# A change to a kernel

A Trainium2 kernel in raw Bass. Each change is traced through the code before it is run; then its result is given, and at the end why.

## The inputs

From the reference program:

~~~python
kernel_name = 'mk_vit_tower_d1_tok_img1024_r4_d2c3ae'
~~~

The reference program's inputs, by name, type and shape:

~~~text
x: float32 [16, 3, 96, 96]
L0_tok_W1: float32 [768, 256]
L0_tok_b1: float32 [256]
L0_tok_W2: float32 [256, 256]
L0_tok_b2: float32 [256]
L0_attn_w_norm_in: float32 [256]
L0_attn_w_norm_out: float32 [256]
L0_attn_router_w1: float32 [256, 128]
L0_attn_router_w2: float32 [128, 3]
L0_attn_router_b2: float32 [3]
L0_attn_ttt_w1: float32 [256, 64]
L0_attn_ttt_b1: float32 [64]
L0_attn_ttt_w2: float32 [64, 32]
L0_attn_ttt_b2: float32 [32]
L0_attn_lambdas: float32 [8]
L0_attn_slr_wq1: float32 [256, 32]
L0_attn_slr_wq2: float32 [256, 32]
L0_attn_slr_wk1: float32 [256, 32]
L0_attn_slr_wk2: float32 [256, 32]
L0_attn_slr_wv: float32 [256, 32]
L0_attn_slr_wo: float32 [32, 256]
L0_attn_slr_lam: float32 []
L0_attn_landmarks: float32 [64, 256]
L0_attn_mix_w: float32 [512, 256]
L0_attn_bus_compress: float32 [256, 128]
L0_attn_bus_expand: float32 [128, 256]
L0_attn_bus_publish: float32 [128, 128]
L0_ffn_W_fc: float32 [1024, 256]
L0_ffn_W_proj: float32 [256, 1024]
~~~

## The kernel

This version passes the check below. Parts that the changes do not touch are left out, as marked.

~~~python
from contextlib import ExitStack
import numpy as np
import concourse.bass as bass
from concourse import mybir
ALU = mybir.AluOpType
ACT = mybir.ActivationFunctionType
F32 = mybir.dt.float32
F32R = mybir.dt.float32r
AX = mybir.AxisListType
P = 128
D = 256
DF = D // P
B = 16
GRID = 6
S = GRID * GRID
T = B * S
PATCH = 16
KP = 3 * PATCH * PATCH // P
DH = 32
SLOTS = 64
BUS = 128
F = 1024
MF = F // P
PAIR = 2 * S
NPAIR = B // 2
HALF = 64
HEADS = 8
EPS_LN = 1e-5
EPS_RMS = 1.1920929e-07
BETA, THRESHOLD, NUM_STEPS = 0.9, 1.0, 5
G_IMAGES = (10, 6)
G_TILES = (3, 2)
G_FIRST = (0, G_IMAGES[0])
G_TOKENS = tuple(n * S for n in G_IMAGES)
G_AT = (0, G_TOKENS[0])
NG = len(G_IMAGES)
NB = max(G_IMAGES)
NT = sum(G_TILES)
GT = max(G_TOKENS)
TILES = [(g, G_AT[g] + j * (G_TOKENS[g] // G_TILES[g]), G_TOKENS[g] // G_TILES[g])
         for g in range(NG) for j in range(G_TILES[g])]
TILES_OF = [[t for t, tile in enumerate(TILES) if tile[0] == g] for g in range(NG)]
PAIRS_OF = [range(G_FIRST[g] // 2, (G_FIRST[g] + G_IMAGES[g]) // 2) for g in range(NG)]
NBUF = 3
WARM = 8
WC = 512
# ... lines 47 to 82 left out
def build(nc, v_d, pw0_d, pw1_d, a_d, b_d, c_d, f_d, p_d, out_d):
    thresholds = spike_thresholds()
    ctx = ExitStack()
    with ctx:
        def sb(name, shape, dtype=F32):
            return ctx.enter_context(nc.sbuf_tensor(name, shape, dtype))
# ... lines 89 to 106 left out
        wf = pw[:, 0:DF * F]
        wp = pw[:, DF * F:DF * F + MF * D]
        wf_hi, wf_lo = sb("wf_hi", [P, DF * F], F32R), sb("wf_lo", [P, DF * F], F32R)
        wp_hi, wp_lo = sb("wp_hi", [P, MF * D], F32R), sb("wp_lo", [P, MF * D], F32R)
        w2 = wa[:, W2_AT:B2_AT].rearrange("p (k n) -> p k n", k=DF)
        b2 = wa[:, B2_AT:PACK_A]
        b1, w_in, lam = vec[:, 0:2], vec[:, 2:4], vec[:, 4:6]
# ... lines 114 to 120 left out
        mix = wc[:, 0:BUS_AT].rearrange("p (k n) -> p k n", k=2 * DF)
        compress_t = wc[:, BUS_AT:BUS_AT + D]
        publish_t = wc[:, BUS_AT + D:BUS_AT + D + BUS]
        expand = wc[:, BUS_AT + D + BUS:PACK_C]
# ... lines 125 to 131 stand in the diff
        var_scale = sb("var_scale", [P, 2])
        var_shift = sb("var_shift", [P, 2])
        lam_scan = sb("lam_scan", [P, DF, GT])
        one_minus_lam = sb("one_minus_lam", [P, DF])
# ... lines 136 to 181 left out
        arc_p = sb("arc_p", [B, SLOTS])
        comb = sb("comb", [SLOTS + DH, T])
        ssm = sb("ssm", [P, DF, T])
        sqj = sb("sqj", [P, D])
        ssq = sb("ssq", [P, NT])
        rve = sb("rve", [P, NT])
        rr = sb("rr", [P, NT])
# ... lines 189 to 195 stand in the diff
        ve2 = sb("ve2", [P, NT])
        rs2 = sb("rs2", [P, NT])
        yhat = rms
        f_hi, f_lo = sb("f_hi", [P, DF, T], F32R), sb("f_lo", [P, DF, T], F32R)
        relu = sb("relu", [P, NBUF, GT])
        square = sb("square", [P, NBUF, GT])
        count, result = xhat, a
# ... lines 203 to 217 stand in the diff
        ps_r = bank[5][:, 0:DF * B].rearrange("p (f b) -> p f b", f=DF)
        ps_hid = bank[5][:, 64:64 + B]
        ps_lg = bank[5][:, 128:128 + 3 * B].rearrange("p (j b) -> p j b", j=3)
        ps_arc = bank[4][0:B, 0:SLOTS]
        ps_arct = bank[4][0:SLOTS, 64:64 + B]
        PT = [[(0, PAIRS_OF[0][0:3]), (1, PAIRS_OF[0][3:])], [(1, PAIRS_OF[1])]]
        def ps_pt(b, n):
            return bank[b][0:PAIR, 0:n * P].rearrange("p (j q) -> p j q", j=n)
        def ps_c(g):
            return bank[(7, 4)[g]][SLOTS:SLOTS + DH, 0:G_TOKENS[g]]
        O_AT = [(2, 0), (2, D), (3, 0), (6, 0), (6, D)]
# ... lines 229 to 232 left out
        def ps_o(t):
            b_, at = O_AT[t]
            return bank[b_][:, at:at + D]
        def ps_x(t):
            return bank[X_BANKS[t]][:, 0:D]
        def ps_m(g, f):
            return bank[5][:, f * NB:f * NB + G_IMAGES[g]]
        def ps_row(g):
            return bank[5][0:G_IMAGES[g], D:2 * D]
        def ps_yt(t):
            return bank[YT_BANKS[t]][:, 0:D].rearrange("p (f n) -> p f n", f=DF)
        def ps_f(i):
# ... lines 245 to 260 stand in the diff
        s = {n: sem(n) for n in names}
        pw0_in = [sem(f"pw0_in{k}") for k in range(KP)]
        pw1_in = [sem(f"pw1_in{h}") for h in range(2)]
        K1 = KP // 2
        G1 = KP * W0
# ... lines 266 to 288 left out
        def _(pool):
# ... lines 290 to 305 left out
            g_.affine_select(out=ident[:, :], in_=ident[:, :], compare_op=ALU.not_equal, fill=1.0,
                             base=0, pattern=[[-1, P]], channel_multiplier=1).then_inc(s["const_ready"], 1)
            for g in range(NG):
                t_, n_ = TILES_OF[g][0], TILES[TILES_OF[g][0]][2]
                part = image_sum[:, t_:t_ + G_TILES[g], :]
                g_.affine_select(out=part, in_=part, compare_op=ALU.is_ge, fill=0.0, base=G_AT[g],
                                 pattern=[[n_, G_TILES[g]], [-S, B]],
                                 channel_multiplier=1).then_inc(s["const_zero"], 1)
            g_.affine_select(out=image_row[:, :], in_=image_row[:, :], compare_op=ALU.is_ge, fill=0.0,
                             base=0, pattern=[[1, GT]], channel_multiplier=-S).then_inc(s["const_zero"], 1)
            pool.wait_ge(s["const_zero"], 6)
            for g in range(NG):
                t_, n_ = TILES_OF[g][0], TILES[TILES_OF[g][0]][2]
                part = image_sum[:, t_:t_ + G_TILES[g], :]
                g_.affine_select(out=part, in_=part, compare_op=ALU.is_ge, fill=0.0, base=S - 1 - G_AT[g],
# ... lines 321 to 342 stand in the diff
                g_.tensor_tensor(rs[0:n, t, :], ve[0:n, t, :], minus_half[0:n, :], ALU.pow).then_inc(s["rs_ready"], 1)
            def rms_power(t):
                n = TILES[t][2]
                pool.wait_ge(s["rve_ready"], t + 1)
                g_.tensor_tensor(rr[0:n, t:t + 1], rve[0:n, t:t + 1], minus_half[0:n, 0:1],
                                 ALU.pow).then_inc(s["rr_ready"], 1)
            def add_residual(t):
                n = TILES[t][2]
                pool.wait_ge(s["out2_ready"], t + 1)
                g_.tensor_tensor(h1p[0:n, t, :], out2[0:n, t, :], h0[0:n, t, :], ALU.add).then_inc(s["h1p_ready"], 1)
# ... lines 353 to 357 left out
            def low_part(w, hi, lo, c, hi_ready, lo_ready):
                pool.wait_ge(hi_ready, c + 1)
                at = slice(c * WC, (c + 1) * WC)
                g_.tensor_tensor(lo[:, at], w[:, at], hi[:, at].bitcast(F32), ALU.subtract).then_inc(lo_ready, 1)
            def wf_low(c):
                low_part(wf, wf_hi, wf_lo, c, s["wfhi_ready"], s["wflo_ready"])
            def wp_low(c):
                low_part(wp, wp_hi, wp_lo, c, s["wphi_ready"], s["wplo_ready"])
            def hid_low(i):
                g, m = divmod(i, MF)
                pool.wait_ge(s["square_ready"], i + 1)
                pool.wait_ge(s["hidhi_ready"], i + 1)
# ... lines 370 to 376 stand in the diff
                g_.tensor_copy(rw2_b[:, j, :], rw2[:, j:j + 1].to_broadcast([P, P])).then_inc(s["rw2b_ready"], 1)
            pool.wait_ge(s["c_in"], 16)
            pool.wait_ge(s["lam_ready"], 2 * DF + 1)
            for f in range(DF):
                g_.tensor_scalar(mix_ssm[:, f, :], mix[:, f, :], one_minus_lam[:, f:f + 1], None,
# ... lines 382 to 404 stand in the diff
        @block.scalar
        def _(act):
            e = nc.scalar
            act.dma_start(vec[:, :], v_d).then_inc(s["v_in"], 16)
            act.wait_ge(s["warm_ready"], 2)
            e.activation(loaded[:, 0:1], loaded[:, 1:2], ACT.Silu)
            for k in range(KP):
                act.wait_ge(pw0_in[k], 16)
                e.activation(pw_hi[:, k * W0:(k + 1) * W0], pw[:, k * W0:(k + 1) * W0],
                             ACT.Copy).then_inc(s["pwhi_ready"], 1)
# ... lines 415 to 419 left out
            def silu(g):
                for m in range(DF):
                    act.wait_ge(s["z_ready"], g * DF + m + 1)
                    e.activation(hidden[:, m, group_span(g)], ps_z(g, m), ACT.Silu,
                                 bias=b1[:, m:m + 1]).then_inc(s["hidden_ready"], 1)
            def normed(t):
                n = TILES[t][2]
                act.wait_ge(s["nm_ready"], t + 1)
                e.activation(xhat[0:n, t, :], h0[0:n, t, :], ACT.Identity, bias=nm[0:n, t, 1:2],
                             scale=rs[0:n, t, 1:2]).then_inc(s["xhat_ready"], 1)
            def layernorm(t):
                n = TILES[t][2]
                e.activation(a[0:n, t, :], h0[0:n, t, :], ACT.Identity, bias=nm[0:n, t, 0:1],
                             scale=rs[0:n, t, 0:1]).then_inc(s["a_ready"], 1)
            def take_xt(t):
                _, t0, n = TILES[t]
                act.wait_ge(s["xt_ready"], t + 1)
                e.activation(xT[:, 0, t0:t0 + n], ps_xt(t, 0)[:, 0:n], ACT.Copy,
                             scale=w_in[:, 0:1]).then_inc(s["xt_act"], 1)
            def take_q(g):
                act.wait_ge(s["qk_ready"], g + 1)
                e.activation(qs[:, Q_AT[g]:Q_AT[g] + G_TOKENS[g]], ps_qk[g][0:2 * DH, :], ACT.Copy,
                             scale=float(DH) ** -0.5).then_inc(s["q_taken"], 1)
            def take_v(g):
                act.wait_ge(s["v_ready"], g + 1)
                j0, n = PAIRS_OF[g][0], len(PAIRS_OF[g])
                e.activation(vs[:, j0:j0 + n, :].rearrange("p j d -> p (j d)"), ps_v[g],
                             ACT.Copy).then_inc(s["v_taken"], 1)
            def router_hidden():
                act.wait_ge(s["r_ready"], 1)
                e.activation(rexp[:, :], ps_hid, ACT.Exp, scale=-1.0 / S).then_inc(s["rexp_ready"], 1)
            def exps(g):
                j0, n = PAIRS_OF[g][0], len(PAIRS_OF[g])
                act.wait_ge(s["sh_ready"], g + 1)
                e.activation(se[:, :, j0:j0 + n, :], sh[:, :, j0:j0 + n, :], ACT.Exp).then_inc(s["se_ready"], 1)
            def exp_router():
                act.wait_ge(s["lg_shift"], 1)
                e.activation(lge[:, :, :], lgd[:, :, :], ACT.Exp).then_inc(s["lg_exp"], 1)
            def exp_arc():
                act.wait_ge(s["arcb_ready"], 1)
                e.activation(arc_e[:, :], ps_arc, ACT.Exp, bias=arc_b[:, :],
                             scale=float(D) ** -0.5, accum_out=arc_s[:, :]).then_inc(s["arce_ready"], 1)
            def take_probs(n_, g, part):
                act.wait_ge(s["pt_ready"], n_ + 1)
                b_, js = PT[g][part]
                e.activation(probs_t[:, js[0]:js[0] + len(js), :].rearrange("k j (i q) -> k j i q", i=2),
                             ps_pt(b_, len(js)).rearrange("k j (i q) -> k j i q", i=2)[:, :, :, 0:S],
                             ACT.Copy).then_inc(s["pt_taken"], 1)
            def squares(t):
                n = TILES[t][2]
# ... lines 470 to 481 stand in the diff
                e.activation(f_hi[:, :, t0:t0 + n], ps_yt(t)[:, :, 0:n], ACT.Copy).then_inc(s["fhi_ready"], 1)
            def high_part(w, hi, c, ready):
                at = slice(c * WC, (c + 1) * WC)
                e.activation(hi[:, at], w[:, at], ACT.Copy).then_inc(ready, 1)
            def relu_of(i):
                g = i // MF
# ... lines 488 to 490 left out
                e.activation(relu[:, i % NBUF, 0:G_TOKENS[g]], ps_f(i), ACT.Relu).then_inc(s["relu_ready"], 1)
            def hid_high(i):
                g, m = divmod(i, MF)
                act.wait_ge(s["relu_ready"], i + 1)
                e.activation(hid_hi[:, m, group_span(g)], relu[:, i % NBUF, 0:G_TOKENS[g]],
# ... lines 496 to 550 stand in the diff
            for i in range(NG * MF):
# ... lines 552 to 558 stand in the diff
        @block.tensor
        def _(pe):
            mm = nc.tensor.matmul
            def mm_split(out, left, right, start, stop):
                mm(out, left[0], right[1], start=start, stop=False)
                mm(out, left[1], right[0], start=False, stop=False)
                return mm(out, left[0], right[0], start=False, stop=stop)
            def warm_up():
                pe.wait_ge(s["warm_ready"], 1)
                for _ in range(WARM):
                    mm(bank[7][:, :], warm[:, 0:P], warm[:, :], start=True, stop=True)
            def tokenizer_up(g, ks):
# ... lines 571 to 584 left out
            def tokenizer_down(t):
                g, t0, n = TILES[t]
                pe.wait_ge(s["hidden_ready"], DF * (g + 1))
                if t >= 2:
                    pe.wait_ge(s["h0_ready"], t - 1)
                for k in range(DF):
                    last = mm(ps_h(t)[0:n, :], hidden[:, k, t0:t0 + n], w2[:, k, :],
                              start=(k == 0), stop=(k == DF - 1))
                last.then_inc(s["h_ready"], 1)
            def transposes(out, in_, n):
                for f in range(DF):
                    last = nc.tensor.transpose(out(f)[:, 0:n], in_[0:n, f * P:(f + 1) * P], ident[0:n, 0:n])
                return last
# ... lines 598 to 616 stand in the diff
                                  wv[:, k, :], start=(k == 0), stop=(k == DF - 1))
                last.then_inc(s["v_ready"], 1)
            def scores(g):
                pe.wait_ge(s["q_taken"], g + 1)
                pe.wait_ge(s["k_taken"], g + 1)
                if g >= 1:
                    pe.wait_ge(s["sh_ready"], g)
                q0 = Q_AT[g] - G_AT[g]
                for i in range(2):
                    for b in range(G_FIRST[g], G_FIRST[g] + G_IMAGES[g]):
                        row = HALF * (b % 2)
# ... lines 628 to 634 stand in the diff
                    last = mm(ps_hid, rw1[:, k, :], route[:, k, :], start=(k == 0), stop=(k == DF - 1))
                last.then_inc(s["r_ready"], 1)
            def router_logits():
                pe.wait_ge(s["rhid_ready"], 1)
                pe.wait_ge(s["rw2b_ready"], 3)
                for j in range(3):
                    last = mm(ps_lg[:, j, :], rw2_b[:, j, :], rhid[:, :], start=True, stop=True)
                last.then_inc(s["lg_ready"], 1)
            def arc_logits():
                for k in range(DF):
                    last = mm(ps_arc, xT[:, k, S - 1:T:S], lmwo[:, k, 0:SLOTS],
                              start=(k == 0), stop=(k == DF - 1))
                last.then_inc(s["arc_ready"], 1)
            def arc_transpose():
                pe.wait_ge(s["arcp_ready"], 1)
                nc.tensor.transpose(ps_arct, arc_p[:, :], ident[0:B, 0:B]).then_inc(s["arct_ready"], 1)
# ... lines 651 to 657 stand in the diff
                    last.then_inc(s["pt_ready"], 1)
            def context(g):
                pe.wait_ge(s["v_taken"], g + 1)
                pe.wait_ge(s["pt_taken"], len(PT[0]) if g == 0 else len(PT[0]) + len(PT[1]))
                for jj, j in enumerate(PAIRS_OF[g]):
                    last = mm(ps_c(g)[:, jj * PAIR:(jj + 1) * PAIR], vs[:, j, :], probs_t[:, j, :],
                              start=True, stop=True)
                last.then_inc(s["c_ready"], 1)
            def mixer(g, part):
                if part == 1:
                    pe.wait_ge(s["mixs_ready"], DF)
                    pe.wait_ge(s["ssm_ready"], DF * (g + 1))
                for t in TILES_OF[g]:
                    _, t0, n = TILES[t]
                    for k in range(DF):
                        left, right = (xT, mix[:, DF + k, :]) if part == 0 else (ssm, mix_ssm[:, k, :])
                        mm(ps_o(t)[0:n, :], left[:, k, t0:t0 + n], right,
                           start=(part == 0 and k == 0 and O_AT[t][1] == 0), stop=False,
                           skip_group_check=True)
            def mixer_end(g):
                pe.wait_ge(s["c_taken"], g + 1)
                pe.wait_ge(s["arc_taken"], 1)
                for t in TILES_OF[g]:
                    _, t0, n = TILES[t]
                    last = mm(ps_o(t)[0:n, :], comb[:, t0:t0 + n], lmwo_mix[:, :],
# ... lines 683 to 685 left out
            def image_means(g):
                for t in TILES_OF[g]:
                    pe.wait_ge(s["out2_ready"], t + 1)
                    for f in range(DF):
                        n = TILES[t][2]
                        last = mm(ps_m(g, f), out2[0:n, t, f * P:(f + 1) * P],
# ... lines 692 to 694 left out
                last.then_inc(s["m_ready"], 1)
            def bus_rows(g):
                pe.wait_ge(s["mean_ready"], g + 1)
                for k in range(DF):
                    last = mm(ps_row(g), mean[:, g, k, 0:G_IMAGES[g]], bus_w[:, k, :],
                              start=(k == 0), stop=(k == DF - 1))
# ... lines 701 to 714 stand in the diff
                before = [None, None, 1, 3, 2][t]
                if before:
                    pe.wait_ge(s["flo_ready"], before)
                transposes(lambda f: ps_yt(t)[:, f, :], yhat[:, t, :], n).then_inc(s["yt_ready"], 1)
            def mlp_up(i):
                g, m = divmod(i, MF)
                if m == 0:
                    pe.wait_ge(s["fhi_ready"], TILES_OF[g][-1] + 1)
                    pe.wait_ge(s["flo_ready"], TILES_OF[g][-1] + 1)
                if i >= len(FC_BANKS):
                    pe.wait_ge(s["relu_ready"], i - len(FC_BANKS) + 1)
                for k in range(DF):
                    at = slice(k * F + m * P, k * F + (m + 1) * P)
                    last = mm_split(ps_f(i), (wf_hi[:, at], wf_lo[:, at]),
# ... lines 729 to 731 left out
            def mlp_down(t):
                g, t0, n = TILES[t]
                for m in range(MF):
# ... lines 735 to 740 left out
                    if m * D % WC == 0 and t == 0:
                        pe.wait_ge(s["wplo_ready"], m * D // WC + 1)
                    at = slice(m * D, (m + 1) * D)
                    last = mm_split(ps_y(t)[0:n, :], (hid_hi[:, m, t0:t0 + n], hid_lo[:, m, t0:t0 + n]),
                                    (wp_hi[:, at], wp_lo[:, at]), start=(m == 0), stop=(m == MF - 1))
# ... lines 746 to 772 stand in the diff
            for f in range(DF):
# ... lines 774 to 806 stand in the diff
            pe.wait_ge(s["wflo_ready"], DF * F // WC)
            for i in range(MF):
                mlp_up(i)
# ... lines 810 to 824 left out
        def _(dve):
# ... lines 826 to 837 left out
            def h0_add(t):
                n = TILES[t][2]
                dve.wait_ge(s["h_ready"], t + 1)
                v.tensor_tensor(h0[0:n, t, :], ps_h(t)[0:n, :], b2[0:n, :], ALU.add).then_inc(s["h0_ready"], 1)
            def h0_stats(t):
                n = TILES[t][2]
                dve.wait_ge(s["h0_ready"], t + 1)
                v.bn_stats(stats[0:n, t, :], h0[0:n, t, :]).then_inc(s["stats_ready"], 1)
            def h0_moments(t):
                n = TILES[t][2]
                dve.wait_ge(s["stats_ready"], t + 1)
                v.bn_aggr(mv[0:n, t, :], stats[0:n, t, :]).then_inc(s["mv_ready"], 1)
            def h0_var(t):
                n = TILES[t][2]
                dve.wait_ge(s["mv_ready"], t + 1)
                v.scalar_tensor_tensor(ve[0:n, t, :], var_scale[0:n, :], mv[0:n, t, 1:2], var_shift[0:n, :],
                                       ALU.mult, ALU.add).then_inc(s["ve_ready"], 1)
            def neg_mean(t):
                n = TILES[t][2]
                dve.wait_ge(s["rs_ready"], t + 1)
                v.tensor_scalar(nm[0:n, t, :], rs[0:n, t, :], mv[0:n, t, 0:1], -1.0,
                                ALU.mult, ALU.mult).then_inc(s["nm_ready"], 1)
            def take_xt(t):
                _, t0, n = TILES[t]
                dve.wait_ge(s["xt_ready"], t + 1)
                v.tensor_scalar(xT[:, 1, t0:t0 + n], ps_xt(t, 1)[:, 0:n], w_in[:, 1:2], None,
                                ALU.mult).then_inc(s["xt_dve"], 1)
            def take_k(g):
                dve.wait_ge(s["q_taken"], g + 1)
                v.tensor_copy(ks[:, group_span(g)], ps_qk[g][2 * DH:4 * DH, :]).then_inc(s["k_taken"], 1)
            def route_of():
                for f in range(DF):
                    last = v.tensor_reduce(route[:, f, :], xT[:, f, :].rearrange("p (b s) -> p b s", s=S),
                                           AX.X, ALU.add)
# ... lines 872 to 879 stand in the diff
                    last = v.tensor_tensor(sh[:, i, j0:j0 + n, :], ps_s(g, i),
                                           smax[:, i, j0:j0 + n].unsqueeze(2).to_broadcast([P, n, S]),
                                           ALU.subtract)
                last.then_inc(s["sh_ready"], 1)
            def scan(g, f):
                v.tensor_tensor_scan(ssm[:, f, group_span(g)], lam_scan[:, f, 0:G_TOKENS[g]],
                                     xT[:, f, group_span(g)], 0.0, ALU.mult, ALU.add).then_inc(s["ssm_ready"], 1)
            def make_probs(g):
# ... lines 888 to 934 left out
            def arc_shift():
                dve.wait_ge(s["arc_ready"], 1)
                v.tensor_reduce(arc_m[:, :], ps_arc, AX.X, ALU.max).then_inc(s["arcm_ready"], 1)
                dve.wait_ge(s["arcm_ready"], 1)
                v.tensor_scalar(arc_b[:, :], arc_m[:, :], -float(D) ** -0.5, None,
                                ALU.mult).then_inc(s["arcb_ready"], 1)
# ... lines 941 to 946 left out
            def gated_arc():
                dve.wait_ge(s["arct_ready"], 1)
                dve.wait_ge(s["pfull_ready"], 1)
                v.tensor_tensor(comb[0:SLOTS, S - 1:T:S], ps_arct, p_full[0:SLOTS, :],
                                ALU.mult).then_inc(s["arc_taken"], 1)
            def gated_context(g):
                b0, nb = G_FIRST[g], G_IMAGES[g]
                dve.wait_ge(s["gate_ready"], 1)
                dve.wait_ge(s["c_ready"], g + 1)
                v.tensor_tensor(comb[SLOTS:SLOTS + DH, group_span(g)].rearrange("p (b s) -> p b s", s=S),
                                ps_c(g).rearrange("p (b s) -> p b s", s=S),
                                gate[SLOTS:SLOTS + DH, b0:b0 + nb].unsqueeze(2).to_broadcast([DH, nb, S]),
                                ALU.mult).then_inc(s["c_taken"], 1)
# ... lines 960 to 967 stand in the diff
                v.scalar_tensor_tensor(rms[0:n, t, :], ps_o(t)[0:n, :], rr[0:n, t:t + 1], w_out[0:n, :],
                                       ALU.mult, ALU.mult).then_inc(s["rms_ready"], 1)
            def mixer_add(t):
                n = TILES[t][2]
# ... lines 972 to 982 stand in the diff
                v.tensor_scalar(mean[:, g, :, 0:nb],
                                bank[5][:, 0:DF * NB].rearrange("p (f b) -> p f b", f=DF)[:, :, 0:nb],
                                1.0 / S, 0.1, ALU.mult, ALU.mult).then_inc(s["mean_ready"], 1)
            def h1_add(t):
                n = TILES[t][2]
                dve.wait_ge(s["x_ready"], t + 1)
                dve.wait_ge(s["h1p_ready"], t + 1)
                v.tensor_tensor(h1[0:n, t, :], ps_x(t)[0:n, :], h1p[0:n, t, :], ALU.add).then_inc(s["h1_ready"], 1)
# ... lines 991 to 1028 left out
            def spikes(t):
# ... lines 1030 to 1033 left out
                for j in range(1, NUM_STEPS):
                    dve.wait_ge(s["count_ready"], NUM_STEPS * t + j)
                    v.scalar_tensor_tensor(count[0:n, t, :], ps_y(t)[0:n, :], thresholds[j],
                                           count[0:n, t, :], ALU.is_gt, ALU.add).then_inc(s["count_ready"], 1)
                dve.wait_ge(s["count_ready"], NUM_STEPS * (t + 1))
                v.scalar_tensor_tensor(result[0:n, t, :], count[0:n, t, :], 1.0 / NUM_STEPS,
                                       h1[0:n, t, :], ALU.mult, ALU.add).then_inc(s["result_ready"], 1)
            dve.wait_ge(s["v_in"], 16)
# ... lines 1042 to 1098 stand in the diff
            h1_add(2)
            h1_moments(0)
            h1_stats(1)
            h1_var(0)
            h1_stats(2)
            h1_moments(1)
            h1_moments(2)
            h1_var(1)
            h1_var(2)
# ... lines 1108 to 1125 stand in the diff
            h1_stats(3)
            h1_stats(4)
            h1_moments(3)
            h1_moments(4)
# ... lines 1130 to 1155 left out
    lam = np.repeat(np.asarray(i["L0_attn_lambdas"]), D // HEADS).reshape(DF, P).T
# ... lines 1157 to 1183 left out
~~~

## The check

Each version is built for the chip and then run in the instruction-level simulator with its race detector on. The run must end, and the outputs must be finite and agree with the reference within bounds. A version can fail by a data race, a semaphore race, a deadlock, NaN or inf, wrong values, a read of memory that it has not written, or a refusal by the build. The simulator fills memory that was never written with NaN and refuses most reads of bytes that still belong to an earlier tile. The race detector takes semaphore waits and drains, with what follows from them, as order. Queue order serves between TensorE's matmuls and transposes, except in the row-tile case below; on another engine it does not order a compute instruction's write after an earlier compute instruction's read, whatever the distance. It also counts as data races, when nothing orders them, two engines on one PSUM bank and 32-partition quadrant, reads included; two matmuls from different row tiles of one tiling mode into one bank and quadrant; and two Pool instructions in which different Q7 cores both read or both write the same 16 partitions, the cores being counted from each operand's start partition. A wait on an engine's compute instruction covers its earlier compute instructions. Most reads of SBUF or PSUM bytes last written under another tensor's name are refused, padding included.

## Change 1, to the kernel above

~~~diff
--- before.py
+++ after.py
@@ -125,7 +125,6 @@
         ident = sb("ident", [P, P])
         image_sum = sb("image_sum", [P, NT, B])
         image_row = sb("image_row", [NB, GT])
-        image_one = sb("image_one", [NB, GT], F32R)
         minus_half = sb("minus_half", [P, 2])
         warm = sb("warm", [P, 512], mybir.dt.bfloat16)
         loaded = sb("loaded", [P, 2])
@@ -189,7 +188,7 @@
         rms = sb("rms", [P, NT, D])
         h1p = sb("h1p", [P, NT, D])
         mean = sb("mean", [P, NG, DF, NB])
-        row_hi, row_lo = sb("row_hi", [NB, NG, D], F32R), sb("row_lo", [NB, NG, D], F32R)
+        row = sb("row", [NB, NG, D])
         h1 = h1p
         stats2 = sb("stats2", [P, NT, 6])
         mv2 = sb("mv2", [P, NT, 2])
@@ -203,15 +202,16 @@
         bank = [ctx.enter_context(nc.psum_tensor(f"bank{i}", [P, 512], F32)) for i in range(8)]
         def ps_z(g, m):
             return bank[2 * g + m][:, 0:G_TOKENS[g]]
+        XT_BANKS = [6, 0, 6, 2, 2]
         def ps_h(t):
             return bank[4 + t % 2][:, 0:D]
         def ps_xt(t, f):
-            return bank[(6 if t == 1 else 2) + f][:, 0:P]
-        ps_qk = [bank[4][:, 0:G_TOKENS[0]], bank[0][:, 0:G_TOKENS[1]]]
-        ps_v = [bank[5][0:PAIR, 0:len(PAIRS_OF[0]) * DH], bank[1][0:PAIR, 0:len(PAIRS_OF[1]) * DH]]
-        ps_lw = bank[0][0:SLOTS + DH, 0:D]
-        ps_pe = bank[1][:, 0:D]
-        ps_bus = bank[0][:, :].rearrange("p (f n) -> p f n", f=DF)
+            return bank[XT_BANKS[t] + f][:, 0:P]
+        ps_qk = [bank[0][:, 0:n] for n in G_TOKENS]
+        ps_v = [bank[1][0:PAIR, 0:len(js) * DH] for js in PAIRS_OF]
+        ps_lw = bank[4][0:SLOTS + DH, 0:D]
+        ps_pe = bank[5][:, 0:D]
+        ps_bus = bank[4][:, :].rearrange("p (f n) -> p f n", f=DF)
         def ps_s(g, i):
             n = len(PAIRS_OF[g])
             return bank[6 + i][:, 0:n * S].rearrange("p (j k) -> p j k", j=n)
@@ -245,16 +245,16 @@
             return bank[FC_BANKS[i % len(FC_BANKS)]][:, 0:G_TOKENS[i // MF]]
         def ps_y(t):
             return bank[Y_BANKS[t]][:, 0:D]
-        names = """v_in warm_ready rowhi_taken rowlo_taken out2_ready a_in b_in c_in f_in p_in const_zero const_ready pad_ready lam_ready mixs_ready
+        names = """v_in warm_ready out2_ready row_ready row_taken a_in b_in c_in f_in p_in const_zero const_ready pad_ready lam_ready mixs_ready
         rw2b_ready w1lo_ready pwhi_ready pwlo_ready wfhi_ready wflo_ready wphi_ready wplo_ready
         z_ready hidden_ready h_ready h0_ready stats_ready mv_ready ve_ready rs_ready nm_ready
         xhat_ready a_ready xt_ready xt_act xt_dve lw_ready pe_ready bus_ready lw_taken
-        pe_taken bus_taken qk_ready q_taken k_taken v_ready v_taken rsum_ready route_ready r_ready
+        pe_taken bus_taken qk_ready q_taken k_taken v_ready v_taken route_ready r_ready
         rexp_ready rden_ready rrec_ready rhid_ready lg_ready lg_added lg_max lg_shift lg_exp lg_sum lg_gsum lg_rec gate_ready
         pfull_ready s_ready smax_ready sh_ready se_ready ssum_ready srec_ready sfac_ready neg_ready
         sp_ready probs_ready pt_ready pt_taken c_ready c_taken arc_ready arcm_ready arcb_ready
         arce_ready arcr_ready arcp_ready arct_ready arc_taken ssm_ready o_ready ssq_ready rve_ready
-        rr_ready rms_ready h1p_ready m_ready mean_ready row_ready row_taken x_ready h1_ready
+        rr_ready rms_ready h1p_ready m_ready mean_ready x_ready h1_ready
         stats2_ready mv2_ready ve2_ready rs2_ready yhat_ready yt_ready fhi_ready flo_ready fc_ready
         relu_ready square_ready hidhi_ready hidlo_pool hidlo_dve y_ready count_ready result_ready
         out_sem""".split()
@@ -321,22 +321,12 @@
                                  pattern=[[-n_, G_TILES[g]], [S, B]],
                                  channel_multiplier=-1).then_inc(s["const_ready"], 1)
             g_.affine_select(out=image_row[:, :], in_=image_row[:, :], compare_op=ALU.is_ge, fill=0.0,
-                             base=S - 1, pattern=[[-1, GT]], channel_multiplier=S).then_inc(s["const_zero"], 1)
-            pool.wait_ge(s["const_zero"], 7)
-            g_.tensor_copy(image_one[:, :], image_row[:, :]).then_inc(s["const_ready"], 1)
+                             base=S - 1, pattern=[[-1, GT]], channel_multiplier=S).then_inc(s["const_ready"], 1)
             g_.memset(probs[:, :, :], 0.0).then_inc(s["pad_ready"], 1)
             g_.memset(comb[0:SLOTS, :], 0.0).then_inc(s["pad_ready"], 1)
             for g in range(NG):
                 at = Q_AT[g] + G_TOKENS[g]
                 g_.memset(qs[:, at:at + HALF - S], 0.0).then_inc(s["pad_ready"], 1)
-            pool.wait_ge(s["v_in"], 16)
-            for f in range(DF):
-                g_.tensor_copy(lam_scan[:, f, :], lam[:, f:f + 1].to_broadcast([P, GT])).then_inc(s["lam_ready"], 1)
-            pool.wait_ge(s["lam_ready"], DF)
-            for f in range(DF):
-                g_.memset(lam_scan[:, f, :].rearrange("p (b s) -> p b s", s=S)[:, :, 0:1],
-                          0.0).then_inc(s["lam_ready"], 1)
-            g_.tensor_scalar(one_minus_lam[:, :], lam, -1.0, 1.0, ALU.mult, ALU.add).then_inc(s["lam_ready"], 1)
             def ln_power(t):
                 n = TILES[t][2]
                 pool.wait_ge(s["ve_ready"], t + 1)
@@ -370,7 +360,17 @@
                 g_.tensor_tensor(hid_lo[:, m, group_span(g)], square[:, i % NBUF, 0:G_TOKENS[g]],
                                  hid_hi[:, m, group_span(g)].bitcast(F32),
                                  ALU.subtract).then_inc(s["hidlo_pool"], 1)
-            for t in range(NT):
+            for t in TILES_OF[0]:
+                ln_power(t)
+            pool.wait_ge(s["v_in"], 16)
+            for f in range(DF):
+                g_.tensor_copy(lam_scan[:, f, :], lam[:, f:f + 1].to_broadcast([P, GT])).then_inc(s["lam_ready"], 1)
+            pool.wait_ge(s["lam_ready"], DF)
+            for f in range(DF):
+                g_.memset(lam_scan[:, f, :].rearrange("p (b s) -> p b s", s=S)[:, :, 0:1],
+                          0.0).then_inc(s["lam_ready"], 1)
+            g_.tensor_scalar(one_minus_lam[:, :], lam, -1.0, 1.0, ALU.mult, ALU.add).then_inc(s["lam_ready"], 1)
+            for t in TILES_OF[1]:
                 ln_power(t)
             pool.wait_ge(s["b_in"], 16)
             for j in range(3):
@@ -382,23 +382,23 @@
                                  ALU.mult).then_inc(s["mixs_ready"], 1)
             for c in range(DF * F // WC):
                 wf_low(c)
+            wp_low(0)
+            wp_low(1)
             for t in TILES_OF[0]:
                 rms_power(t)
             for t in TILES_OF[0]:
                 add_residual(t)
-            wp_low(0)
+            rms_power(3)
+            rms_power(4)
             ln2_power(0)
             ln2_power(1)
             ln2_power(2)
-            rms_power(3)
-            rms_power(4)
             add_residual(3)
             add_residual(4)
-            wp_low(1)
+            wp_low(2)
             for t in TILES_OF[1]:
                 ln2_power(t)
-            for c in range(2, MF * D // WC):
-                wp_low(c)
+            wp_low(3)
             for i in range(NG * MF):
                 if i % 3 != 2:
                     hid_low(i)
@@ -470,12 +470,12 @@
                 act.wait_ge(s["o_ready"], [1, 1, 2, 3, 3][t])
                 if t >= 1:
                     act.wait_ge(s["ssq_ready"], t)
-                e.activation(sqj[0:n, :], ps_o(t)[0:n, :], ACT.Square,
+                e.activation(sqj[0:n, :], ps_o(t)[0:n, :], ACT.Square, scale=float(D) ** -0.5,
                              accum_out=ssq[0:n, t:t + 1]).then_inc(s["ssq_ready"], 1)
-            def row_high(g):
+            def take_row(g):
                 nb = G_IMAGES[g]
                 act.wait_ge(s["row_ready"], g + 1)
-                e.activation(row_hi[0:nb, g, :], ps_row(g), ACT.Copy).then_inc(s["rowhi_taken"], 1)
+                e.activation(row[0:nb, g, :], ps_row(g), ACT.Copy).then_inc(s["row_taken"], 1)
             def f_high(t):
                 _, t0, n = TILES[t]
                 act.wait_ge(s["yt_ready"], t + 1)
@@ -496,55 +496,54 @@
                              ACT.Square).then_inc(s["hidhi_ready"], 1)
             act.wait_ge(s["v_in"], 16)
             silu(0)
-            silu(1)
-            e.activation(loaded[:, 0:1], loaded[:, 1:2], ACT.Exp)
             normed(0)
             normed(1)
-            take_xt(0)
+            silu(1)
+            normed(2)
+            for t in TILES_OF[0]:
+                take_xt(t)
+            take_q(0)
+            normed(3)
+            take_v(0)
+            normed(4)
             act.wait_ge(s["lw_ready"], 1)
             e.activation(lmwo_mix[:, :], ps_lw, ACT.Copy).then_inc(s["lw_taken"], 1)
-            normed(2)
-            take_xt(1)
             act.wait_ge(s["pe_ready"], 1)
             e.activation(pub_exp[:, :], ps_pe, ACT.Copy).then_inc(s["pe_taken"], 1)
-            take_xt(2)
-            normed(3)
-            normed(4)
-            take_q(0)
-            take_v(0)
             take_xt(3)
             take_xt(4)
+            e.activation(loaded[:, 0:1], loaded[:, 1:2], ACT.Exp)
+            exps(0)
             act.wait_ge(s["bus_ready"], 1)
             e.activation(bus_w[:, :, :], ps_bus, ACT.Copy).then_inc(s["bus_taken"], 1)
             take_q(1)
-            exps(0)
             take_v(1)
+            act.wait_ge(s["f_in"], 16)
+            high_part(wf, wf_hi, 0, s["wfhi_ready"])
+            high_part(wf, wf_hi, 1, s["wfhi_ready"])
+            router_hidden()
+            take_probs(0, 0, 0)
+            take_probs(1, 0, 1)
+            exps(1)
+            exp_arc()
+            exp_router()
             layernorm(0)
-            exps(1)
-            router_hidden()
-            exp_arc()
+            high_part(wf, wf_hi, 2, s["wfhi_ready"])
             layernorm(1)
             layernorm(2)
-            act.wait_ge(s["f_in"], 16)
-            high_part(wf, wf_hi, 0, s["wfhi_ready"])
-            take_probs(0, 0, 0)
-            take_probs(1, 0, 1)
-            exp_router()
-            for c in range(1, DF * F // WC):
-                high_part(wf, wf_hi, c, s["wfhi_ready"])
-            act.wait_ge(s["p_in"], 16)
-            high_part(wp, wp_hi, 0, s["wphi_ready"])
-            for t in TILES_OF[1]:
-                layernorm(t)
             for t in TILES_OF[0]:
                 squares(t)
             take_probs(2, 1, 0)
-            high_part(wp, wp_hi, 1, s["wphi_ready"])
-            row_high(0)
-            high_part(wp, wp_hi, 2, s["wphi_ready"])
-            high_part(wp, wp_hi, 3, s["wphi_ready"])
+            high_part(wf, wf_hi, 3, s["wfhi_ready"])
+            layernorm(3)
+            layernorm(4)
+            act.wait_ge(s["p_in"], 16)
+            high_part(wp, wp_hi, 0, s["wphi_ready"])
+            take_row(0)
             squares(3)
             squares(4)
+            for c in range(1, MF * D // WC):
+                high_part(wp, wp_hi, c, s["wphi_ready"])
             f_high(0)
             f_high(1)
             f_high(2)
@@ -552,7 +551,7 @@
                 relu_of(i)
                 hid_high(i)
                 if i == 1:
-                    row_high(1)
+                    take_row(1)
                 if i == 3:
                     f_high(3)
                     f_high(4)
@@ -598,19 +597,23 @@
             def transpose_x(t):
                 n = TILES[t][2]
                 pe.wait_ge(s["xhat_ready"], t + 1)
-                if t >= 2:
-                    before = 1 if t == 2 else t
+                before = [None, None, 1, None, 4][t]
+                if before:
                     pe.wait_ge(s["xt_act"], before)
                     pe.wait_ge(s["xt_dve"], before)
                 transposes(lambda f: ps_xt(t, f), xhat[:, t, :], n).then_inc(s["xt_ready"], 1)
             def queries_keys(g):
                 pe.wait_ge(s["xt_act"], TILES_OF[g][-1] + 1)
                 pe.wait_ge(s["xt_dve"], TILES_OF[g][-1] + 1)
+                if g >= 1:
+                    pe.wait_ge(s["k_taken"], g)
                 for k in range(DF):
                     last = mm(ps_qk[g], wqk[:, k, :], xT[:, k, group_span(g)],
                               start=(k == 0), stop=(k == DF - 1))
                 last.then_inc(s["qk_ready"], 1)
             def values(g):
+                if g >= 1:
+                    pe.wait_ge(s["v_taken"], g)
                 for jj, j in enumerate(PAIRS_OF[g]):
                     for k in range(DF):
                         last = mm(ps_v[g][:, jj * DH:(jj + 1) * DH], xT[:, k, j * PAIR:(j + 1) * PAIR],
@@ -628,7 +631,7 @@
                         last = mm(ps_s(g, i)[row:row + HALF, (b - G_FIRST[g]) // 2, :],
                                   qs[i * DH:(i + 1) * DH, q0 + b * S:q0 + b * S + HALF],
                                   ks[i * DH:(i + 1) * DH, b * S:(b + 1) * S], start=True, stop=True)
-                last.then_inc(s["s_ready"], 1)
+                    last.then_inc(s["s_ready"], 1)
             def router_up():
                 pe.wait_ge(s["route_ready"], 1)
                 for k in range(DF):
@@ -651,7 +654,7 @@
             def transpose_probs(g):
                 pe.wait_ge(s["probs_ready"], 2 * (g + 1))
                 if g >= 1:
-                    pe.wait_ge(s["pt_taken"], 1)
+                    pe.wait_ge(s["pt_taken"], len(PT[0]))
                 for b_, js in PT[g]:
                     for jj, j in enumerate(js):
                         last = nc.tensor.transpose(ps_pt(b_, len(js))[:, jj, :], probs[:, j, :], ident[:, :])
@@ -701,14 +704,12 @@
                 last.then_inc(s["row_ready"], 1)
             def bus_spread(g):
                 nb = G_IMAGES[g]
-                pe.wait_ge(s["rowhi_taken"], g + 1)
-                pe.wait_ge(s["rowlo_taken"], g + 1)
+                pe.wait_ge(s["row_taken"], g + 1)
                 for t in TILES_OF[g]:
                     _, t0, n = TILES[t]
                     at = t0 - G_AT[g]
-                    mm(ps_x(t)[0:n, :], image_one[0:nb, at:at + n], row_lo[0:nb, g, :], start=True, stop=False)
-                    mm(ps_x(t)[0:n, :], image_one[0:nb, at:at + n], row_hi[0:nb, g, :],
-                       start=False, stop=True).then_inc(s["x_ready"], 1)
+                    mm(ps_x(t)[0:n, :], image_row[0:nb, at:at + n], row[0:nb, g, :],
+                       start=True, stop=True).then_inc(s["x_ready"], 1)
             def transpose_y(t):
                 n = TILES[t][2]
                 pe.wait_ge(s["yhat_ready"], t + 1)
@@ -746,27 +747,29 @@
                 last.then_inc(s["y_ready"], 1)
             warm_up()
             tokenizer_up(0, range(KP))
-            tokenizer_up(1, range(K1))
+            tokenizer_up(1, range(2))
             pe.wait_ge(s["a_in"], 16)
             for t in TILES_OF[0]:
                 tokenizer_down(t)
-            tokenizer_up(1, range(K1, KP))
-            for t in TILES_OF[1]:
-                tokenizer_down(t)
+            tokenizer_up(1, range(2, KP))
             pe.wait_ge(s["const_ready"], 9)
             transpose_x(0)
+            transpose_x(1)
+            tokenizer_down(3)
+            transpose_x(2)
+            tokenizer_down(4)
             pe.wait_ge(s["b_in"], 16)
+            queries_keys(0)
+            values(0)
+            pe.wait_ge(s["h0_ready"], NT)
             pe.wait_ge(s["c_in"], 16)
             for k in range(DF):
                 last = mm(ps_lw, lmwo[:, k, :], mix[:, k, :], start=(k == 0), stop=(k == DF - 1))
             last.then_inc(s["lw_ready"], 1)
-            transpose_x(1)
+            pe.wait_ge(s["pad_ready"], 2 + NG)
+            scores(0)
+            transpose_x(3)
             mm(ps_pe, publish_t, expand, start=True, stop=True).then_inc(s["pe_ready"], 1)
-            transpose_x(2)
-            pe.wait_ge(s["h0_ready"], NT)
-            queries_keys(0)
-            values(0)
-            transpose_x(3)
             transpose_x(4)
             pe.wait_ge(s["lw_taken"], 1)
             pe.wait_ge(s["pe_taken"], 1)
@@ -774,33 +777,30 @@
                 last = mm(ps_bus[:, f, :], compress_t[:, f * P:(f + 1) * P], pub_exp[:, :],
                           start=True, stop=True)
             last.then_inc(s["bus_ready"], 1)
-            pe.wait_ge(s["pad_ready"], 2 + NG)
-            scores(0)
-            pe.wait_ge(s["bus_taken"], 1)
             queries_keys(1)
             values(1)
+            mixer(0, 0)
+            pe.wait_ge(s["bus_taken"], 1)
+            arc_logits()
+            mixer(0, 1)
+            router_up()
+            pe.wait_ge(s["k_taken"], 2)
+            pe.wait_ge(s["v_taken"], 2)
             scores(1)
-            mixer(0, 0)
-            arc_logits()
-            pe.wait_ge(s["v_taken"], 1)
-            router_up()
-            mixer(0, 1)
+            transpose_probs(0)
             router_logits()
-            pe.wait_ge(s["v_taken"], 2)
-            transpose_probs(0)
-            arc_transpose()
             pe.wait_ge(s["sh_ready"], 2)
             context(0)
+            arc_transpose()
+            mixer_end(0)
             mixer(1, 0)
-            mixer_end(0)
+            mixer(1, 1)
             transpose_probs(1)
-            mixer(1, 1)
+            context(1)
             pe.wait_ge(s["lg_added"], 1)
             image_means(0)
-            context(1)
             bus_rows(0)
             mixer_end(1)
-            pe.wait_ge(s["const_ready"], 9)
             bus_spread(0)
             for t in TILES_OF[0]:
                 transpose_y(t)
@@ -872,8 +872,8 @@
                 last.then_inc(s["route_ready"], 1)
             def shift_scores(g):
                 j0, n = PAIRS_OF[g][0], len(PAIRS_OF[g])
-                dve.wait_ge(s["s_ready"], g + 1)
                 for i in range(2):
+                    dve.wait_ge(s["s_ready"], 2 * g + i + 1)
                     v.tensor_reduce(smax[:, i, j0:j0 + n], ps_s(g, i), AX.X, ALU.max).then_inc(s["smax_ready"], 1)
                 for i in range(2):
                     dve.wait_ge(s["smax_ready"], 2 * g + i + 1)
@@ -960,8 +960,8 @@
             def rms_arg(t):
                 n = TILES[t][2]
                 dve.wait_ge(s["ssq_ready"], t + 1)
-                v.tensor_scalar(rve[0:n, t:t + 1], ssq[0:n, t:t + 1], 1.0 / D, EPS_RMS,
-                                ALU.mult, ALU.add).then_inc(s["rve_ready"], 1)
+                v.tensor_scalar(rve[0:n, t:t + 1], ssq[0:n, t:t + 1], EPS_RMS, None,
+                                ALU.add).then_inc(s["rve_ready"], 1)
             def mixer_out(t):
                 n = TILES[t][2]
                 dve.wait_ge(s["rr_ready"], t + 1)
@@ -972,11 +972,6 @@
                 dve.wait_ge(s["rms_ready"], t + 1)
                 dve.wait_ge(s["a_ready"], t + 1)
                 v.tensor_tensor(out2[0:n, t, :], rms[0:n, t, :], a[0:n, t, :], ALU.add).then_inc(s["out2_ready"], 1)
-            def row_low(g):
-                nb = G_IMAGES[g]
-                dve.wait_ge(s["rowhi_taken"], g + 1)
-                v.tensor_tensor(row_lo[0:nb, g, :], ps_row(g), row_hi[0:nb, g, :].bitcast(F32),
-                                ALU.subtract).then_inc(s["rowlo_taken"], 1)
             def take_mean(g):
                 nb = G_IMAGES[g]
                 dve.wait_ge(s["m_ready"], g + 1)
@@ -1042,57 +1037,69 @@
             v.tensor_scalar(neg_lam[:, :], slr_lam, -1.0, None, ALU.mult).then_inc(s["neg_ready"], 1)
             dve.wait_ge(s["a_in"], 16)
             dve.wait_ge(s["const_ready"], 9)
-            for i in range(NT + 3):
-                if i < NT:
+            for i in range(5):
+                if i < 3:
                     h0_add(i)
-                if 1 <= i <= NT:
+                if 1 <= i <= 3:
                     h0_moments(i - 1)
-                if i < NT:
+                if i < 3:
                     h0_stats(i)
-                if 1 <= i <= NT:
+                if 1 <= i <= 3:
                     h0_var(i - 1)
-                if 2 <= i < NT + 2:
+                if 2 <= i:
                     neg_mean(i - 2)
-                if 3 <= i <= 5:
-                    take_xt(i - 3)
+            take_xt(0)
+            take_xt(1)
+            h0_add(3)
+            take_xt(2)
+            h0_stats(3)
+            h0_moments(3)
+            h0_add(4)
+            h0_var(3)
+            h0_stats(4)
+            neg_mean(3)
+            h0_moments(4)
             take_k(0)
+            h0_var(4)
+            neg_mean(4)
+            shift_scores(0)
             take_xt(3)
             take_xt(4)
-            shift_scores(0)
-            take_k(1)
             dve.wait_ge(s["lam_ready"], 2 * DF + 1)
             dve.wait_ge(s["xt_act"], NT)
             dve.wait_ge(s["xt_dve"], NT)
+            scan(0, 0)
+            scan(0, 1)
             route_of()
             dve.wait_ge(s["neg_ready"], 1)
             dve.wait_ge(s["pad_ready"], 2 + NG)
+            take_k(1)
             make_probs(0)
+            router_hidden()
+            arc_shift()
             shift_scores(1)
-            scan(0, 0)
-            scan(0, 1)
-            arc_shift()
-            router_hidden()
-            make_probs(1)
+            router_shift()
             arc_probs()
-            router_shift()
             scan(1, 0)
             router_gates()
+            gated_context(0)
             gated_arc()
-            gated_context(0)
             scan(1, 1)
+            make_probs(1)
             dve.wait_ge(s["b_in"], 16)
             rms_arg(0)
             rms_arg(1)
+            rms_arg(2)
             mixer_out(0)
-            rms_arg(2)
             mixer_out(1)
             mixer_add(0)
             mixer_out(2)
             mixer_add(1)
             mixer_add(2)
+            gated_context(1)
             take_mean(0)
-            gated_context(1)
-            row_low(0)
+            rms_arg(3)
+            rms_arg(4)
             h1_add(0)
             h1_add(1)
             h1_stats(0)
@@ -1108,18 +1115,15 @@
             make_yhat(0)
             make_yhat(1)
             make_yhat(2)
+            mixer_out(3)
             f_low(0)
-            rms_arg(3)
             f_low(1)
-            rms_arg(4)
             f_low(2)
-            mixer_out(3)
             mixer_out(4)
             mixer_add(3)
             mixer_add(4)
             take_mean(1)
             square_of(0)
-            row_low(1)
             square_of(1)
             h1_add(3)
             h1_add(4)
~~~

### Trace

1. Hunks in order.
- Declarations: `image_one` goes; `row_hi`/`row_lo` become `row` in F32.
- PSUM map: `XT_BANKS = [6, 0, 6, 2, 2]`; `ps_qk` both in bank 0, `ps_v` both in bank 1, `ps_lw` and `ps_bus` in bank 4, `ps_pe` in bank 5.
- Names: `rowhi_taken`, `rowlo_taken` and `rsum_ready` go; `row_ready`, `row_taken` stay.
- Pool constants: the second `image_row` select increments `const_ready`; the `lam_scan` block moves between `ln_power(2)` and `ln_power(3)`.
- Pool order: `wp_low(0)`, `wp_low(1)` now precede `rms_power(0..2)`; `wp_low(2)`, `wp_low(3)` move.
- ScalarE: `squares` gains a scale, `take_row` replaces `row_high`, the main sequence is reordered.
- TensorE: waits in `transpose_x`, `queries_keys`, `values`, `transpose_probs`; `s_ready` per `i`; one-matmul `bus_spread`; reordered sequence.
- VectorE: `s_ready` waits `2 * g + i + 1`, `rms_arg` as a plain add, `row_low` gone, reordered sequence.

2. Sizes. Tokens are 360 and 216; the tiles are three of 120 and two of 108. `DF * F // WC` = 2048/512 = 4 and `MF * D // WC` = 2048/512 = 4. SBUF use shrinks.

3. Is `image_row` finished before `bus_spread` reads it? `const_ready` loses the copy's increment and gains the select's, so the count stays the same. TensorE waits `const_ready` 9 before `transpose_x(0)`, well ahead of `bus_spread`, so the removed later wait is redundant. The select follows `pool.wait_ge(s["const_zero"], 6)`, which orders it after the first `image_row` pass. Both `bus_spread` operands are F32 in SBUF, as are those of the other plain matmuls.

4. Banks 6/7 and 0/1 for the transposes. `transpose_x(0)` writes 6/7 after the warm-up, which is also TensorE. `transpose_x(1)` writes 0/1, last read by `silu(0)`; `tokenizer_down` waited `hidden_ready` 2. `transpose_x(2)` returns to 6/7 and waits `xt_act` 1 and `xt_dve` 1, the readers of tile 0. `transpose_x(3)` writes 2/3, last read by `silu(1)`; `tokenizer_down(3)` waited `hidden_ready` 4. `transpose_x(4)` waits 4 on both. These are ordered.

5. Banks 0 and 1 later. `queries_keys(0)` waits `xt_act` and `xt_dve` 3, covering tile 1. `queries_keys(1)` waits `k_taken` 1, and `take_k` itself waited `q_taken`. `values(1)` waits `v_taken` 1. `transpose_probs(0)` comes after waits `k_taken` 2 and `v_taken` 2. `transpose_probs(1)` in bank 1 waits `pt_taken` 2. No open reader remains.

6. Banks 4 and 5. `ps_lw` and `ps_pe` follow `h0_ready` 5. `ps_bus` follows `lw_taken`; `arc_logits` follows `bus_taken`; `router_up` in bank 5 follows `pe_taken`. `context(1)` writes bank 4 partitions 64 to 95 after `mixer_end(0)` waited `arc_taken`. Ordered.

7. Scores. `last.then_inc(s["s_ready"], 1)` now sits in the `i` loop, giving 1, 2 for group 0 and 3, 4 for group 1; `shift_scores` waits 1, 2 and then 3, 4. VectorE may read bank 6 while TensorE writes bank 7, which are different banks. `scores(1)` waits `sh_ready` 1, and `mixer(1, 0)` in bank 6 comes after `sh_ready` 2.

8. The rms arithmetic. Scale D^-0.5 inside `Square` gives x²/D, so `ssq` is already the mean and `rms_arg` adds only EPS_RMS. The value matches the old form.

9. Early progress. VectorE's `neg_mean(3)` needs `ln_power(3)`, now behind the Pool `lam` block, which needs only `v_in` and its own increments. ScalarE's `take_q(0)` needs `queries_keys(0)`, which needs `take_xt(2)` on both engines, and each stands earlier in its queue. ScalarE's `router_hidden` needs `router_up`, which needs `route_of` and, through `mixer(0, 1)`, `scan(0, 1)`; both come before VectorE waits for `rexp_ready`. This part moves.

10. Does the Pool reordering move too? Pool runs `wf_low(0..3)`, then `wp_low(0)`, `wp_low(1)`, then `for t in TILES_OF[0]: rms_power(t)`. `low_part` does `pool.wait_ge(hi_ready, c + 1)`, so:
- `wf_low(3)` needs `wfhi_ready` 4;
- `wp_low(0)` needs `wphi_ready` 1;
- `wp_low(1)` needs `wphi_ready` 2.

11. ScalarE supplies these in its own order: `high_part(wf, ..., 3, ...)`, `layernorm(3)`, `layernorm(4)`, wait `p_in`, `high_part(wp, wp_hi, 0, ...)`, `take_row(0)`, `squares(3)`, `squares(4)`, then `for c in range(1, MF * D // WC): high_part(wp, wp_hi, c, ...)`. `wfhi_ready` 4 can be reached: before it come `squares(0..2)`, which need `mixer_end(0)`, and `take_probs(2, 1, 0)`, which needs `make_probs(1)`. In VectorE's order `make_probs(1)` stands before `mixer_out(0)`, so neither needs `rr_ready`. `wphi_ready` 1 follows. The second increment of `wphi_ready` stands behind `take_row(0)`.

12. What does `take_row(0)` need? `act.wait_ge(s["row_ready"], g + 1)` is `row_ready` 1, from TensorE's `bus_rows(0)`. That waits `mean_ready` 1, from `take_mean(0)`, which waits `m_ready` 1, from `image_means(0)`. That does `pe.wait_ge(s["out2_ready"], t + 1)` up to 3. `out2_ready` comes from `mixer_add`, which waits `rms_ready`, from `mixer_out(t)`, which does `dve.wait_ge(s["rr_ready"], t + 1)`.

13. `rr_ready` is incremented in `rms_power`, on Pool. `rms_power(0)` stands behind `wp_low(1)` in Pool's program, whose wait is `wphi_ready` 2. The circle is:
- Pool at `wp_low(1)` waits for ScalarE's `high_part` of chunk 1;
- ScalarE at `take_row(0)` waits for `row_ready`;
- TensorE at `image_means(0)` waits for `out2_ready`;
- VectorE at `mixer_out(0)` waits for `rr_ready`;
- Pool has not reached `rms_power(0)`.

14. Could another line break it? The printed `wphi_ready` increments are only the `high_part(wp, ...)` calls: chunk 0 before `take_row(0)`, chunks 1 to 3 after `squares(4)`. The Trainium skill's page on the architecture says each engine has its own instruction stream and they synchronise only through semaphores; a sequencer stopped at a wait does not run later instructions of its program. In the old order Pool ran `rms_power(0..2)` and `add_residual` before `wp_low(0)`, and ScalarE placed chunk 1 before `row_high(0)`, so no circle arose there. The new order moved both ends.

15. Remaining places, briefly. `squares(3)` and the chunks behind it are never reached. `tokenizer_up(1, range(2))` depends on waits in lines 571 to 584, which are left out, so nothing is concluded there. `take_row` writes F32 `row` from PSUM on ScalarE, and `bus_spread` waits `row_taken`; both are sound but come after the stall.

16. Weighing. No data race or refusal shows in the printed lines before the stall, and the circle in step 13 holds on every schedule, since all of its waits are unconditional. The forecast is that the run stops with Pool, ScalarE, TensorE and VectorE each waiting on the next.

Verdict before the run: it deadlocks (chance of passing: 3 in 100).

### Result

The version deadlocked.

~~~text
DeadlockException: Deadlock detected!
simulate(): machine quiescent with 52 timeline(s) still parked — deadlock:
  core 0 I-1193: parked on SemWait { wait: SyncWait { sync_type: semaphore, id: 190, ant_name: Some("rr_ready"), wait_mode: sem_ge_imm, wait_value: Some(1), wait_reg: None }, receive_overhead_ns: 7 }
  core 0 I-153: parked on SemWait { wait: SyncWait { sync_type: semaphore, id: 121, ant_name: Some("wphi_ready"), wait_mode: sem_ge_imm, wait_value: Some(2), wait_reg: None }, receive_overhead_ns: 35 }
[cut]
~~~

## Trying a fix

Step 13 found this circle. The parked wait `rr_ready` 1 is VectorE's in `mixer_out(0)`; the parked wait `wphi_ready` 2 is Pool's in `wp_low(1)`. The other parked waits are cut. Pool must run `rms_power(0)` before it asks for chunk 1.

~~~diff
--- before.py
+++ after.py
@@ -384,5 +384,4 @@
                 wf_low(c)
             wp_low(0)
-            wp_low(1)
             for t in TILES_OF[0]:
                 rms_power(t)
@@ -396,4 +395,5 @@
             add_residual(3)
             add_residual(4)
+            wp_low(1)
             wp_low(2)
             for t in TILES_OF[1]:
~~~

Pool then reaches `rms_power(0)` to `rms_power(2)` after only `wphi_ready` 1, which ScalarE supplies before `take_row(0)`. Chunk 1 comes after `squares(4)`, which needs nothing behind `wp_low(1)`, and the chunks stay in order, so every `wplo_ready` count holds. `wp_low(0)` stays early as the change intended. The remaining risk is a bank or buffer race in the later, partly unprinted MLP part that the stall hid; the printed waits there look ordered. Chance of passing: 85 in 100.

The patched version passed the check.

The run confirms that chunk 1's wait was the only fault the check met; it was not run on a chip. The patch cures it and gives up only `wp_low(1)`'s early place. "after only `wphi_ready` 1" is too narrow: `wf_low(3)` waits for `wfhi_ready` 4, and `rms_power(t)` for `rve_ready`. "Pool must run" holds for ScalarE's printed order; chunk 1 before `take_row(0)` is another place to mend, untested. The later MLP part was a guess.

## Why change 1 failed

The deciding rule comes from the code's waits and from the Trainium skill's architecture overview: each engine has its own instruction stream, and they synchronise only through semaphores. Before the change, `rms_power(0..2)` preceded `wp_low(0)`, and `high_part(wp, wp_hi, 1, ...)` preceded `row_high(0)`. The skill's page on hangs lists unsatisfiable semaphore waits as a cause, so a chip would hang too (not run).

The trace in hindsight. Steps 10 to 14 decided the verdict and hold. The printed part of the message confirms the Pool and VectorE ends; the ScalarE and TensorE waits follow from the code. The aside in step 3 on the other plain matmuls is too broad, since `warm_up` multiplies `warm`, which is bfloat16. Step 1 says that `wp_low(3)` moves, but it stands after `ln2_power(4)` and before the `hid_low` loop in both versions; of the last two chunks only `wp_low(2)` moves. Neither slip touches the verdict.

Step 11 is borne out: Pool stopped at chunk 1 of `wp`, so `wfhi_ready` 4 and `wphi_ready` 1 had been reached. Step 15 left `tokenizer_up(1, range(2))` open because its waits are in left-out lines; the stall shows that the run got well past it. Steps 3 to 8 named no second fault, and the patched version met none in the check.

To carry over. When work is moved earlier on one in-order engine, or its producer later on another, list the waits now standing before each increment, and follow them from engine to engine until they end or return to the moved instruction.
